# A change to a kernel

A Trainium2 kernel in raw Bass. Each change is traced through the code before it is run; then its result is given, and at the end why.

## The inputs

From the reference program:

~~~python
kernel_name = 'mk_adj_ffn_d2_adj_r2_2b304d'
~~~

The reference program's inputs, by name, type and shape:

~~~text
x: float32 [8192, 128]
adj: int32 [8192, 8192]
L0_gnn_W: float32 [128, 128]
L0_gnn_a: float32 [256, 1]
L0_ffn_W_gat: float32 [128, 16]
L0_ffn_att_src: float32 [4, 4]
L0_ffn_att_dst: float32 [4, 4]
L0_ffn_b_gat: float32 [16]
L0_ffn_ln_gamma: float32 [16]
L0_ffn_ln_beta: float32 [16]
L0_ffn_W1: float32 [4, 128, 256]
L0_ffn_b1: float32 [4, 256]
L0_ffn_W2: float32 [4, 256, 128]
L0_ffn_b2: float32 [4, 128]
L0_ffn_edge_index: int32 [2, 524288]
L1_gnn_W1: float32 [128, 128]
L1_gnn_b1: float32 [128]
L1_gnn_W2: float32 [128, 128]
L1_gnn_Ww: float32 [1, 128]
L1_gnn_bw: float32 [1]
L1_ffn_router_w: float32 [8, 128]
L1_ffn_w1: float32 [8, 341, 128]
L1_ffn_w2: float32 [8, 128, 341]
L1_ffn_w3: float32 [8, 341, 128]
~~~

## The kernel

This version passes the check below. Parts that the changes do not touch are left out, as marked.

~~~python
import math
from contextlib import ExitStack
import concourse.bass as bass
from concourse import mybir
ALU = mybir.AluOpType
ACT = mybir.ActivationFunctionType
AX = mybir.AxisListType
F32 = mybir.dt.float32
BF16 = mybir.dt.bfloat16
I32 = mybir.dt.int32
U16 = mybir.dt.uint16
U8 = mybir.dt.uint8
# ... lines 13 to 26 left out
class Chain:
    def __init__(self, eng, sem):
        self.eng, self.sem, self.n = eng, sem, 0
    def __call__(self, ins):
        self.n += 1
        ins.then_inc(self.sem, 1)
        self.eng.wait_ge(self.sem, self.n)
class Phase:
# ... lines 35 to 48 left out
    def sem(self, name):
        sem = self.nc.alloc_semaphore(f"{self.tag}_{name}")
        self.taken.append(sem.num)
        return sem
    def sems(self, *names):
        return [self.sem(n) for n in names]
# ... lines 55 to 78 left out
def project_edges(nc, ident, x, X, W_gat, att_src, att_dst, XT, tab, tab_out, rows):
# ... lines 80 to 86 left out
    with Phase(nc, "pj1") as ph:
# ... lines 88 to 97 left out
        x_in = [ph.sem(f"x_in{q}") for q in range(Q)]
# ... lines 99 to 189 left out
def sort_and_project(nc, ident, edge_index, N, rec, plan, ctl, repeat,
# ... lines 191 to 206 left out
    with Phase(nc, "sort") as ph:
# ... lines 208 to 214 left out
        with Phase(nc, "pack") as pk:
# ... lines 216 to 269 left out
            raw_in = [pk.sem(f"raw_in{k}") for k in range(NR)]
            pk_out = [pk.sem(f"pk_out{k}") for k in range(2)]
# ... lines 272 to 283 left out
            x_in = [pk.sem(f"x_in{k}") for k in range(4)]
            h_out = [pk.sem(f"h_out{k}") for k in range(2)]
# ... lines 286 to 591 left out
        with Phase(nc, "bucket") as pb:
# ... lines 593 to 616 left out
            raw_in = [pb.sem(f"raw_in{k}") for k in range(NRB)]
            pk_out = [pb.sem(f"pk_out{k}") for k in range(2)]
# ... lines 619 to 626 left out
            with nc.Block() as block:
# ... lines 628 to 660 left out
                def _(sp):
# ... lines 662 to 667 left out
                    with sp.Fori(0, fills) as i:
                        sp.dma_start(slots[:, bass.ds(i * (FILL * NF), FILL * NF), :], empty[:]).then_inc(fill_out, 16)
                    groups = sp.value_load(ctl[0:1, 2:3], min_val=1, max_val=CE // GB)
                    with sp.Fori(0, groups) as i:
                        sp.wait_ge(placed, i + 1)
                        sp.sem_inc(passed, 1)
                        sp.dma_start(plan[:, bass.ds(i * GB, GB), :], recs[:, bass.ds(i * GB, GB), :]).then_inc(plan_out, 16)
# ... lines 675 to 682 left out
                def _(dve):
# ... lines 684 to 689 left out
                    def hots(out, i):
                        return nc.vector.tensor_tensor(out, tile_no[:], partB[:, bass.ds(i * GB, GB)].unsqueeze(1).to_broadcast([P, NF, GB]), ALU.is_equal)
# ... lines 692 to 711 left out
                    with dve.Fori(0, groups) as i:
                        step = LoopSteps(dve, dve_step, first + 8 + i * EDGE)
                        cols = bass.ds(i * GB, GB)
# ... lines 715 to 731 left out
                    with dve.Fori(0, same_groups) as i:
                        for b in range(2):
                            dve.wait_ge(same_counted, 2 * i + b + 1)
                            cols = bass.ds(i * GC + b * HC, GC)
# ... lines 736 to 759 left out
                    pack(range(FIRST))
                    pe.wait_ge(held_ok, 1)
                    nc.tensor.matmul(BASE[:, 0, 0:NF], tri[:], held[:], start=True, stop=True)
                    nc.tensor.matmul(BASE[:, 1, 0:NF], ones[:], held[:], start=True, stop=True).then_inc(base_ok, 1)
                    pack(range(FIRST, UNITS))
                    with pe.Fori(0, same_groups) as i:
                        for b in range(2):
                            pe.wait_ge(same_hot, 2 * i + b + 1)
                            for c in range(GC):
                                ins = nc.tensor.matmul(HISTC[:, 0:NF], OPC[b][:, :, c], OFC[b][:, :, c], start=False, stop=False, skip_group_check=True)
                            ins.then_inc(same_counted, 1)
                    nc.tensor.matmul(HISTC[:, 0:NF], zero[:], zero[:, 0:NF], start=False, stop=True, skip_group_check=True).then_inc(same_ok, 1)
def scatter_records(nc, pool, ph, rec, plan, ctl):
    HC = 8
    GROUP = 2 * HC
    LAST = rec.shape[0] - 1
    ahead = ph.sbuf("ahead", [P, GROUP, 3], I32)
    part = [ph.sbuf(f"part{h}", [P, HC, 3], I32) for h in range(2)]
    ahead_in, copied, passed = ph.sem("ahead_in"), ph.sem("part_copied"), ph.sem("scat_passed")
    scat = [ph.sem(f"scat{h}") for h in range(2)]
    groups = pool.value_load(ctl[0:1, 0:1], min_val=2, max_val=(plan.shape[1] - GROUP) // GROUP)
    pool.dma_start(ahead[:], plan[:, 0:GROUP, :]).then_inc(ahead_in, 16)
    def group(i):
        pool.wait_ge(ahead_in, i * 16 + 16)
        pool.sem_inc(passed, 1)
        for h in range(2):
            if not isinstance(i, int):
                pool.wait_ge(scat[h], i * (16 * HC))
                pool.sem_inc(passed, 1)
            nc.gpsimd.tensor_copy(part[h][:], ahead[:, h * HC:(h + 1) * HC, :]).then_inc(copied, 1)
            pool.wait_ge(copied, 2 * i + h + 1)
            pool.sem_inc(passed, 1)
            if h:
                pool.dma_start(ahead[:], plan[:, bass.ds((i + 1) * GROUP, GROUP), :]).then_inc(ahead_in, 16)
            for c in range(HC):
                pool.indirect_dma_start(rec, bass.IndirectOffsetOnAxis(ap=part[h][:, c, 2:3], axis=0),
                                        part[h][:, c, 0:2], None, bounds_check=LAST, oob_is_err=False).then_inc(scat[h], 16)
    group(0)
    with pool.Fori(1, groups) as i:
        group(i)
    scattered = pool.snap(groups * (16 * HC))
    loaded = pool.snap(groups * 16 + 16)
    for h in range(2):
        pool.wait_ge(scat[h], scattered)
        pool.sem_inc(passed, 1)
    pool.wait_ge(ahead_in, loaded)
    pool.sem_inc(passed, 1)
def one_hots_across(nc, off_hot, part_hot, value, off, part, NF, GC):
    return (nc.vector.tensor_tensor(off_hot[:], value[:, 0:NF, :], off.unsqueeze(1).to_broadcast([P, NF, GC]), ALU.is_equal),
            nc.vector.tensor_tensor(part_hot[:], value[:], part.unsqueeze(1).to_broadcast([P, P, GC]), ALU.is_equal))
def top_two(nc, step, score, left, sel, best, free):
    NE = score.shape[2]
    T = score.shape[1]
    src = score
    for k in range(2):
        step(nc.vector.tensor_reduce(best[:, k, :], src, AX.X, ALU.max))
        step(nc.vector.tensor_tensor(sel[k], src, best[:, k, :].unsqueeze(2).to_broadcast([P, T, NE]), ALU.is_equal))
        step(nc.vector.memset(free, 1.0))
        for e in range(NE):
            step(nc.vector.tensor_tensor(sel[k][:, :, e], sel[k][:, :, e], free, ALU.mult))
            if e < NE - 1:
                step(nc.vector.tensor_tensor(free, free, sel[k][:, :, e], ALU.subtract))
        if k == 0:
            step(nc.vector.scalar_tensor_tensor(out=left, in0=sel[0], scalar=-LOW, in1=score, op0=ALU.mult, op1=ALU.add))
            src = left
def edge_gates(nc, ident, rec, tab, tab_out, rows, ctl, repeat, b_gat, ln_gamma, ln_beta, G, XT, W1, b1, W2, b2, y, YB, y_in):
    N, TW = tab.shape
    NE = G.shape[2]
    HE = b_gat.shape[0]
    NH = HE // NE
    T = N // P
    VW = NH + HE
    CK = 16
    RG = T // CK
    MOST = rec.shape[0] // (P * T)
    rv = rec.rearrange("(p c) k -> p c k", p=P)
    D, HID = W1.shape[1], W1.shape[2]
    K = HID // P
    NG = N // BANK
    GQ = BANK // P
# ... lines 840 to 845 stand in the diff
        near = ph.sbuf("near", [P, T, 3 * NH], BF16)
        ext = ph.sbuf("ext", [P, 2 * NH])
        levels = ph.sbuf("levels", [1, 1], I32)
        offs = ph.sbuf("offs", [1, 1], I32)
        shift = ph.sbuf("shift", [P, 1])
        agg = ph.sbuf("agg", [P, T, HE])
        todo = ph.sbuf("todo", [P, T, NH])
        lastrow = ph.sbuf("lastrow", [P, TW])
        par = ph.sbuf("par", [P, 3, HE])
        RC = [ph.sbuf(f"RC{k}", [P, CK, 2], I32) for k in range(RG)]
        rc_in = [ph.sem(f"rc_in{k}") for k in range(RG)]
        with Phase(nc, "pre") as pp:
            rest = pp.sbuf("rest", [P, T, NH])
            col = pp.sbuf("col", [2 * NH, 1])
            diag = pp.sbuf("diag", [2 * NH, 2 * NH])
            one8 = pp.sbuf("one8", [2 * NH, P])
            lev = pp.sbuf("lev", [1, NH + 1])
            PS = pp.psum("ps", [P, 2, BANK])
            dve_step, ext_ok, turned, diag_ok, all_ok = pp.sems("dve_step", "ext_ok", "turned", "diag_ok", "all_ok")
            with nc.Block() as block:
                @block.sync
                def _(sp):
                    sp.dma_start(RC[0][:], rv[:, 0:CK, :]).then_inc(rc_in[0], 16)
                @block.vector
                def _(dve):
                    step = Chain(dve, dve_step)
                    step(nc.vector.tensor_reduce(ext[:, 0:NH], a_src.rearrange("p t h -> p h t"), AX.X, ALU.max))
                    step(nc.vector.tensor_reduce(ext[:, NH:2 * NH], a_src.rearrange("p t h -> p h t"), AX.X, ALU.min))
                    step(nc.vector.tensor_scalar(ext[:, NH:2 * NH], ext[:, NH:2 * NH], -1.0, None, ALU.mult))
                    step(nc.vector.memset(one8[:], 1.0))
                    dve.sem_inc(ext_ok, 1)
                    step(nc.vector.tensor_copy(near[:, :, 0:NH], a_dst))
                    step(nc.vector.tensor_tensor(rest[:], a_dst, near[:, :, 0:NH], ALU.subtract))
                    step(nc.vector.tensor_copy(near[:, :, NH:2 * NH], rest[:]))
                    dve.wait_ge(turned, 1)
                    step(nc.vector.tensor_reduce(col[:], PS[0:2 * NH, 0, 0:P], AX.X, ALU.max))
                    step(nc.vector.tensor_scalar(diag[:], ident[0:2 * NH, 0:2 * NH], col[:], None, ALU.mult))
                    dve.sem_inc(diag_ok, 1)
                    step(nc.vector.tensor_tensor(rest[:], rest[:], near[:, :, NH:2 * NH], ALU.subtract))
                    step(nc.vector.tensor_copy(near[:, :, 2 * NH:3 * NH], rest[:]))
                    step(nc.vector.memset(agg[:], 0.0))
                    step(nc.vector.memset(todo[:], 1.0))
                    step(nc.vector.memset(shift[:], LEVEL))
                    step(nc.vector.memset(offs[:], 0))
                    dve.wait_ge(all_ok, 1)
                    step(nc.vector.tensor_copy(ext[:], PS[:, 1, 0:2 * NH]))
                    step(nc.vector.tensor_tensor(lev[:, 0:NH], ext[0:1, 0:NH], ext[0:1, NH:2 * NH], ALU.add))
                    step(nc.vector.tensor_reduce(lev[:, NH:NH + 1], lev[:, 0:NH], AX.X, ALU.max))
                    step(nc.vector.tensor_scalar(lev[:, NH:NH + 1], lev[:, NH:NH + 1], 1.0, 1.0 / LEVEL, ALU.add, ALU.mult))
                    step(nc.vector.tensor_scalar(lev[:, NH:NH + 1], lev[:, NH:NH + 1], 1.0, float(MOST_LEVELS), ALU.add, ALU.min))
                    step(nc.vector.tensor_copy(levels[:], lev[:, NH:NH + 1]))
                @block.tensor
                def _(pe):
                    pe.wait_ge(ext_ok, 1)
                    nc.tensor.transpose(PS[0:2 * NH, 0, 0:P], ext[:], ident[:]).then_inc(turned, 1)
                    pe.wait_ge(diag_ok, 1)
                    nc.tensor.matmul(PS[:, 1, 0:2 * NH], one8[:], diag[:], start=True, stop=True).then_inc(all_ok, 1)
        with Phase(nc, "edges") as pr:
            GT = [pr.sbuf(f"GT{k}", [P, CK, TW]) for k in range(RG)]
            node_no = pr.sbuf("node_no", [P, P])
            identB = pr.sbuf("identB", [P, P], BF16)
            OH = [pr.sbuf(f"OH{k}", [P, CK, P], BF16) for k in range(RG)]
            OHT = pr.sbuf("OHT", [P, CK, P], BF16)
            VP = pr.sbuf("VP", [P, CK, 3, VW], BF16)
            df = pr.sbuf("df", [P, CK])
            adv = pr.sbuf("adv", [P, CK, NH])
            lim = pr.sbuf("lim", [P, CK, NH])
            most = pr.sbuf("most", [P, CK, NH])
            lg = pr.sbuf("lg", [P, CK, NH])
            z = pr.sbuf("z", [P, CK, NH])
            val = pr.sbuf("val", [P, CK, VW])
            rem = pr.sbuf("rem", [P, CK, VW])
            red = [pr.sbuf(f"red{k}", [P, HK, VW]) for k in range(2)]
            acc = pr.sbuf("acc", [P, T, VW])
            nz = pr.sbuf("nz", [P, T, 2, NH])
            ny = pr.sbuf("ny", [P, 2, T, NH])
            den = pr.sbuf("den", [P, T, NH])
            good = pr.sbuf("good", [P, T, NH])
            A = YB[2][:].rearrange("p e (c w) -> p (e c w)", c=4).rearrange("p (k t e) -> p k t e", k=2, t=T)
            b2f = YB[3][:, 0, :].rearrange("p (e d) -> p e d", e=NE)
            b2lo = YB[3][:, 1:3, :].rearrange("p k (e d) -> p k e d", e=NE)
            up = pr.sbuf("up", [P, NE, HID])
            down = pr.sbuf("down", [P, NE, K, D])
            b1col = pr.sbuf("b1col", [P, NE, K])
            b2part = pr.sbuf("b2part", [P, NE, D], BF16)
            b2s = pr.sbuf("b2s", [P, NE, GQ, D], BF16)
            oneB = pr.sbuf("oneB", [P, P], BF16)
            HH = [[YB[0][:, b * K + k, :] for k in range(K)] for b in range(2)]
            YS = [YB[1][:, e, :] for e in range(NE)]
            HP = pr.psum("hp", [P, K, BANK])
            YP = pr.psum("yp", [P, BANK])
            TB = [pr.psum(f"tb{h}", [P, HK * P], BF16) for h in range(2)]
            LK = pr.psum("lk", [P, BANK])
            OUT = [pr.psum(f"out{h}", [P, BANK]) for h in range(2)]
            level_ok, oh_ok, turned, oht_ok, lk_ok, lk_read, z_ok, w_ok, gt_read, vp_ok, sc_ok, acc_ok = pr.sems(
                "level_ok", "oh_ok", "turned", "oht_ok", "lk_ok", "lk_read", "z_ok", "w_ok", "gt_read", "vp_ok", "sc_ok", "acc_ok")
            dve_step, node_ok, node_exp, passed, counted, last_in, id_ok = pr.sems(
                "dve_step", "node_ok", "node_exp", "passed", "counted", "last_in", "id_ok")
            w_in, b2_clear, b2_in, b2_ok, h_ok, hid_ok, y_ok, y_used = pr.sems(
                "w_in", "b2_clear", "b2_in", "b2_ok", "h_ok", "hid_ok", "y_ok", "y_used")
            y_out = [pr.sem(f"y_out{e}") for e in range(NE)]
            gt_in = [pr.sem(f"gt_in{k}") for k in range(RG)]
            START, IN_CHUNK, AHEAD, AT_END = 11, 20, 13, 12
            far = 1 << 21
            def rounds_of(eng):
                return eng.value_load(ctl[0:1, 1:2], min_val=LEAD + 1, max_val=MOST)
            def levels_of(eng):
                return eng.value_load(levels[0:1, 0:1], min_val=1, max_val=MOST_LEVELS)
            def begin(eng, l):
                eng.wait_ge(level_ok, l + 1)
                eng.sem_inc(passed, 1)
                return eng.value_load(offs[0:1, 0:1], min_val=0, max_val=far)
            with nc.Block() as block:
                @block.sync
                def _(sp):
                    def load(first, g, k):
                        sp.wait_ge(gt_read, k + 1)
                        sp.sem_inc(passed, 1)
                        sp.dma_start(RC[g][:], rv[:, first, :]).then_inc(rc_in[g], 16)
                    sp.wait_ge(b2_clear, 1)
                    for r in range(NB2):
                        sp.dma_start(b2f[32 * r:32 * r + 1, :, :], b2.rearrange("(o e) d -> o e d", o=1)).then_inc(b2_in, 16)
                    sp.dma_start(up[:], W1.rearrange("e c h -> c e h")).then_inc(w_in, 16)
                    for k in range(K):
                        sp.dma_start(down[:, :, k, :], W2[:, k * P:(k + 1) * P, :].rearrange("e h c -> h e c")).then_inc(w_in, 16)
                    for e in range(NE):
                        for k in range(K):
                            sp.dma_start(b1col[:, e, k:k + 1], b1[e, k * P:(k + 1) * P].rearrange("(h o) -> h o", o=1)).then_inc(w_in, 16)
                    sp.wait_ge(tab_out, 16)
                    sp.dma_start(lastrow[:], tab[N - 1:N, :].to_broadcast([P, TW])).then_inc(last_in, 16)
                    for k, v in enumerate((b_gat, ln_gamma, ln_beta)):
                        sp.dma_start(par[:, k, :], v.rearrange("(o c) -> o c", o=1).to_broadcast([P, HE])).then_inc(last_in, 16)
                    before = sp.value_load(ctl[0:1, 5:6], min_val=LEAD, max_val=MOST - 1)
                    n = levels_of(sp)
                    with sp.Fori(0, n) as l:
                        off = begin(sp, l)
                        with sp.Fori(0, before) as r:
                            for g in range(RG):
                                load(bass.ds(r * T + (g + 1) * CK, CK), (g + 1) % RG, (off + r) * RG + g + 1)
                        end = off + before
                        for g in range(RG - 1):
                            load(bass.ds(before * T + (g + 1) * CK, CK), g + 1, end * RG + g + 1)
                        load(slice(0, CK), 0, end * RG + RG)
                    total = begin(sp, n)
                    sp.wait_ge(rc_in[0], total * 16 + 16)
                    sp.sem_inc(passed, 1)
                @block.gpsimd
                def _(pool):
                    nc.gpsimd.iota(node_no[:], pattern=[[1, P]], base=0, channel_multiplier=0,
                                   allow_small_or_imprecise_dtypes=True).then_inc(counted, 1)
                    pool.wait_ge(tab_out, 16)
                    rounds = rounds_of(pool)
                    n = levels_of(pool)
                    with pool.Fori(0, n) as l:
                        off = begin(pool, l)
                        with pool.Fori(0, rounds) as r:
                            for g in range(RG):
                                pool.wait_ge(gt_read, (off + r) * RG + g + 1)
                                pool.sem_inc(passed, 1)
# ... lines 1005 to 1010 stand in the diff
                def _(dve):
                    rounds = rounds_of(dve)
                    step = LoopSteps(dve, dve_step)
                    now = step.now
                    nc.vector.memset(b2f, 0.0).then_inc(b2_clear, 1)
                    nc.vector.tensor_copy(identB[:], ident[:]).then_inc(id_ok, 1)
                    now(nc.vector.memset(acc[:], 0.0))
                    dve.sem_inc(gt_read, RG)
                    dve.sem_inc(lk_read, 1)
                    dve.sem_inc(acc_ok, 1)
                    dve.sem_inc(level_ok, 1)
                    def one_hots(g):
                        now(nc.vector.tensor_copy(df[:], RC[g][:, :, 0]))
                        now(nc.vector.tensor_tensor(OH[g][:], node_no[:].unsqueeze(1).to_broadcast([P, CK, P]),
                                                    df[:].unsqueeze(2).to_broadcast([P, CK, P]), ALU.is_equal))
                        dve.sem_inc(oh_ok, 1)
                    def gather_sums(g, seen):
                        dve.wait_ge(sc_ok, seen)
                        dve.sem_inc(passed, 1)
                        for h in range(2):
                            o = g * CK + h * HK
                            now(nc.vector.tensor_reduce(red[h][:], OUT[h][:, 0:HK * 3 * VW].rearrange("p (c k v) -> p c v k", c=HK, k=3), AX.X, ALU.add))
                            now(nc.vector.tensor_tensor(acc[:, o:o + HK, :], acc[:, o:o + HK, :], red[h][:], ALU.add))
                        dve.sem_inc(acc_ok, 1)
                    dve.wait_ge(counted, 1)
                    dve.wait_ge(rc_in[0], 16)
                    one_hots(0)
                    dve.wait_ge(b2_in, 16 * NB2)
                    now(nc.vector.tensor_copy(b2part[:], b2f))
                    now(nc.vector.tensor_tensor(b2lo[:, 0], b2f, b2part[:], ALU.subtract))
                    step(nc.vector.tensor_copy(b2part[32:64], b2lo[32:64, 0]))
                    now(nc.vector.tensor_copy(b2part[64:P], b2lo[64:P, 0]))
                    now(nc.vector.tensor_tensor(b2lo[64:P, 1], b2lo[64:P, 0], b2part[64:P], ALU.subtract))
                    now(nc.vector.tensor_copy(b2part[64:P], b2lo[64:P, 1]))
                    now(nc.vector.tensor_copy(b2s[:], b2part[:].unsqueeze(2).to_broadcast([P, NE, GQ, D])))
                    now(nc.vector.memset(oneB[:], 1.0))
                    dve.sem_inc(b2_ok, 1)
                    assert step.n == START, step.n
                    def heads(x):
                        return x.rearrange("p c (h e) -> p c h e", h=NH)
                    def over(x):
                        return x.unsqueeze(3).to_broadcast([P, x.shape[1], NH, NE])
                    def among(x, n):
                        return x.unsqueeze(1).to_broadcast([P, n, x.shape[1]])
                    n = levels_of(dve)
                    with dve.Fori(0, n) as l:
                        off = begin(dve, l)
                        step = LoopSteps(dve, dve_step, START + off * (RG * IN_CHUNK) + l * (AHEAD + AT_END))
                        now = step.now
                        dve.wait_ge(last_in, 64)
                        now(nc.vector.tensor_tensor(nz[:, :, 0, :], a_src, a_dst, ALU.add))
                        now(nc.vector.tensor_tensor(nz[:, :, 1, :], a_dst, among(lastrow[:, HE:HE + NH], T), ALU.add))
                        now(nc.vector.tensor_tensor(ny[:, 0], a_dst, among(ext[:, 0:NH], T), ALU.add))
                        now(nc.vector.scalar_tensor_tensor(out=ny[:, 1], in0=ny[:, 0], scalar=0.2, in1=ny[:, 0], op0=ALU.mult, op1=ALU.max))
                        now(nc.vector.scalar_tensor_tensor(out=nz[:], in0=nz[:], scalar=0.2, in1=nz[:], op0=ALU.mult, op1=ALU.max))
                        now(nc.vector.tensor_scalar(ny[:, 1], ny[:, 1], shift[:], None, ALU.subtract))
                        now(nc.vector.tensor_tensor(nz[:], nz[:], ny[:, 1].unsqueeze(2).to_broadcast([P, T, 2, NH]), ALU.subtract))
                        now(nc.vector.tensor_scalar(nz[:], nz[:], LEVEL, None, ALU.min))
                        dve.sem_inc(node_ok, 1)
                        dve.wait_ge(node_exp, l + 1)
                        dve.sem_inc(passed, 1)
                        own, twin = nz[:, :, 0, :], nz[:, :, 1, :]
                        now(nc.vector.tensor_tensor(twin, twin, repeat[:].unsqueeze(2).to_broadcast([P, T, NH]), ALU.mult))
                        now(nc.vector.tensor_tensor(den[:], own, twin, ALU.add))
                        now(nc.vector.tensor_tensor(heads(A[:, 0]), heads(rows[:, :, 0:HE]), over(own), ALU.mult))
                        now(nc.vector.tensor_tensor(heads(A[:, 1]), over(twin), heads(among(lastrow[:, 0:HE], T)), ALU.mult))
                        now(nc.vector.tensor_tensor(A[:, 0], A[:, 0], A[:, 1], ALU.add))
                        assert step.n == AHEAD, step.n
                        dve.sem_inc(passed, 1)
                        with dve.Fori(0, rounds) as r:
                            step = LoopSteps(dve, dve_step, START + AHEAD + (off + r) * (RG * IN_CHUNK) + l * (AHEAD + AT_END))
                            now = step.now
                            for g in range(RG):
                                k = (off + r) * RG + g
                                dve.wait_ge(lk_ok, k + 2)
                                dve.sem_inc(passed, 1)
                                now(nc.vector.tensor_reduce(adv[:], LK[:, 0:CK * 3 * NH].rearrange("p (c k h) -> p c h k", c=CK, k=3), AX.X, ALU.add))
                                dve.sem_inc(lk_read, 1)
                                now(nc.vector.tensor_tensor(lim[:], adv[:], among(ext[:, 0:NH], CK), ALU.add))
                                now(nc.vector.scalar_tensor_tensor(out=most[:], in0=lim[:], scalar=0.2, in1=lim[:], op0=ALU.mult, op1=ALU.max))
                                now(nc.vector.tensor_scalar(most[:], most[:], shift[:], None, ALU.subtract))
                                dve.wait_ge(gt_in[g], (off + r) * (16 * CK) + 16 * CK)
                                dve.sem_inc(passed, 1)
                                now(nc.vector.tensor_tensor(lg[:], GT[g][:, :, HE:HE + NH], adv[:], ALU.add))
                                now(nc.vector.scalar_tensor_tensor(out=z[:], in0=lg[:], scalar=0.2, in1=lg[:], op0=ALU.mult, op1=ALU.max))
                                now(nc.vector.tensor_tensor(z[:], z[:], most[:], ALU.subtract))
                                now(nc.vector.tensor_scalar(z[:], z[:], LEVEL, None, ALU.min))
                                dve.sem_inc(z_ok, 1)
                                dve.wait_ge(rc_in[(g + 1) % RG], (off + r) * 16 + (16 if g + 1 < RG else 32))
                                dve.sem_inc(passed, 1)
                                one_hots((g + 1) % RG)
                                dve.wait_ge(w_ok, k + 1)
                                dve.sem_inc(passed, 1)
                                now(nc.vector.tensor_tensor(heads(val[:, :, NH:VW]), heads(GT[g][:, :, 0:HE]), over(val[:, :, 0:NH]), ALU.mult))
                                dve.sem_inc(gt_read, 1)
                                now(nc.vector.tensor_copy(VP[:, :, 0, :], val[:]))
                                now(nc.vector.tensor_tensor(rem[:], val[:], VP[:, :, 0, :], ALU.subtract))
                                now(nc.vector.tensor_copy(VP[:, :, 1, :], rem[:]))
                                now(nc.vector.tensor_tensor(rem[:], rem[:], VP[:, :, 1, :], ALU.subtract))
                                now(nc.vector.tensor_copy(VP[:, :, 2, :], rem[:]))
                                dve.sem_inc(vp_ok, 1)
                                gather_sums(g, k + 1)
                            assert step.n == RG * IN_CHUNK, step.n
                        end = off + rounds
                        step = LoopSteps(dve, dve_step, START + AHEAD + end * (RG * IN_CHUNK) + l * (AHEAD + AT_END))
                        now = step.now
                        now(nc.vector.tensor_tensor(den[:], den[:], acc[:, :, 0:NH], ALU.add))
                        now(nc.vector.scalar_tensor_tensor(out=good[:], in0=den[:], scalar=0.5, in1=todo[:], op0=ALU.is_gt, op1=ALU.mult))
                        now(nc.vector.tensor_tensor(todo[:], todo[:], good[:], ALU.subtract))
                        now(nc.vector.tensor_scalar(den[:], den[:], 1e-16, None, ALU.add))
                        now(nc.vector.reciprocal(den[:], den[:]))
                        now(nc.vector.tensor_tensor(den[:], den[:], good[:], ALU.mult))
                        now(nc.vector.tensor_tensor(A[:, 0], A[:, 0], acc[:, :, NH:VW], ALU.add))
                        now(nc.vector.tensor_tensor(heads(A[:, 0]), heads(A[:, 0]), over(den[:]), ALU.mult))
                        now(nc.vector.tensor_tensor(agg[:], agg[:], A[:, 0], ALU.add))
                        now(nc.vector.tensor_scalar(shift[:], shift[:], LEVEL, None, ALU.add))
                        dve.sem_inc(passed, 1)
                        now(nc.vector.tensor_tensor(offs[:], offs[:], ctl[0:1, 1:2], ALU.add))
                        now(nc.vector.memset(acc[:], 0.0))
                        dve.sem_inc(level_ok, 1)
                        assert step.n == AT_END, step.n
                @block.scalar
                def _(act):
                    rounds = rounds_of(act)
                    for e in range(NE):
                        act.sem_inc(y_out[e], 16)
                    act.sem_inc(hid_ok, K)
                    act.sem_inc(y_used, 1)
                    act.sem_inc(oht_ok, 2)
                    def turned_hots(k):
                        act.wait_ge(lk_ok, k + 1)
                        act.sem_inc(passed, 1)
                        for h in range(2):
                            act.wait_ge(turned, k * 2 + h + 1)
                            act.sem_inc(passed, 1)
                            nc.scalar.copy(OHT[:, h * HK:(h + 1) * HK, :].rearrange("p c e -> p (c e)"), TB[h][:]).then_inc(oht_ok, 1)
                    def weights_of(k):
                        act.wait_ge(z_ok, k + 1)
                        act.sem_inc(passed, 1)
                        nc.scalar.activation(val[:, :, 0:NH], z[:], ACT.Exp).then_inc(w_ok, 1)
                    def hidden(u, e):
                        for k in range(K):
                            act.wait_ge(h_ok, u * K + k + 1)
                            act.sem_inc(passed, 1)
                            nc.scalar.activation(HH[e % 2][k], HP[:, k, :], ACT.Gelu, bias=b1col[:, e, k:k + 1]).then_inc(hid_ok, 1)
                    def leave(l, q, u, e):
                        act.wait_ge(y_ok, u + 1)
                        act.sem_inc(passed, 1)
                        act.wait_ge(y_out[e], (l * NG + q) * 16 + 16)
                        act.sem_inc(passed, 1)
                        nc.scalar.copy(YS[e], YP[:]).then_inc(y_used, 1)
                        act.wait_ge(y_used, u + 2)
                        act.sem_inc(passed, 1)
                        act.dma_start(y[q * NE + e + 1], YS[e]).then_inc(y_out[e], 16)
                    act.wait_ge(w_in, 16 * (1 + K + NE * K))
                    n = levels_of(act)
                    with act.Fori(0, n) as l:
                        off = begin(act, l)
                        act.wait_ge(node_ok, l + 1)
                        act.sem_inc(passed, 1)
                        nc.scalar.activation(nz[:], nz[:], ACT.Exp).then_inc(node_exp, 1)
                        with act.Fori(0, LEAD) as r:
                            for g in range(RG):
                                k, q = (off + r) * RG + g, r * RG + g
                                u = (l * NG + q) * NE
                                hidden(u, 0)
# ... lines 1177 to 1183 left out
                        with act.Fori(LEAD, rounds) as r:
                            for g in range(RG):
                                k = (off + r) * RG + g
# ... lines 1187 to 1193 left out
                def _(pe):
                    def hidden(u, e):
                        for k in range(K):
                            pe.wait_ge(hid_ok, u * K + k + 1)
                            pe.sem_inc(passed, 1)
                            nc.tensor.matmul(HP[:, k, :], up[:, e, k * P:(k + 1) * P], XT[:, bass.ds(slab[0] * GQ, GQ), :],
# ... lines 1200 to 1211 left out
                    def look_up(k, g):
# ... lines 1213 to 1222 left out
                        for h in range(2):
                            pe.wait_ge(oht_ok, k * 2 + h + 3)
                            pe.sem_inc(passed, 1)
                            for c in range(h * HK, (h + 1) * HK):
                                ins = nc.tensor.matmul(LK[:, c * 3 * NH:(c + 1) * 3 * NH], OHT[:, c, :], near[:, g * CK + c, :], start=True, stop=True)
                        ins.then_inc(lk_ok, 1)
                    def scatter(k, g):
# ... lines 1230 to 1233 left out
                        for c in range(CK):
# ... lines 1235 to 1244 left out
                    with pe.Fori(0, n) as l:
                        off = begin(pe, l)
                        with pe.Fori(0, LEAD) as r:
                            for g in range(RG):
                                k, q = (off + r) * RG + g, r * RG + g
# ... lines 1250 to 1259 left out
                        with pe.Fori(LEAD, rounds) as r:
                            for g in range(RG):
                                k = (off + r) * RG + g
# ... lines 1263 to 1306 left out
class LoopSteps:
    def __init__(self, eng, sem, base=0):
        self.eng, self.sem, self.base, self.n = eng, sem, base, 0
    def __call__(self, ins):
        self.n += 1
        ins.then_inc(self.sem, 1)
        return self.base + self.n
    def now(self, ins):
        self.eng.wait_ge(self.sem, self(ins))
def attend_leaky(nc, adj, adjT, H, WD, srow, scol, dcol, low, levels, prop, ident, packed_adj, weights, beside):
# ... lines 1317 to 1341 left out
    with Phase(nc, "at0") as ph:
# ... lines 1343 to 1365 left out
        start_ok, sum_ok, sum_out, mean_ok, mean_out, dve_step, passed = ph.sems(
            "start_ok", "sum_ok", "sum_out", "mean_ok", "mean_out", "dve_step", "passed")
# ... lines 1368 to 1371 left out
        in_b = [ph.sem(f"in{b}") for b in range(NR)]
        stored = [ph.sem(f"stored{b}") for b in range(2)]
# ... lines 1374 to 1388 left out
        with nc.Block() as block:
# ... lines 1390 to 1393 left out
            def _(sp):
                def row(i):
                    return srow[bass.ds(i * R, R), :].rearrange("(o c) k -> o (c k)", o=1).to_broadcast([P, R])
# ... lines 1397 to 1472 left out
            def _(dve):
# ... lines 1474 to 1524 left out
                def body(l, i, q, e):
                    step = LoopSteps(dve, dve_step, START + AT_LEVEL + l * (AT_LEVEL + (NB + 1) * IN_BODY) + i * IN_BODY)
                    for v in range(V):
# ... lines 1528 to 1537 left out
                        if v == PROJECT + 3:
                            finish(step, e, bass.ds(i * RT, RT))
# ... lines 1540 to 1614 left out
def attend_route(nc, ident, adjT, X, F, row_w, dcol, low, levels, router_w, slots, tiles):
# ... lines 1616 to 1630 left out
    with Phase(nc, "at1") as ph:
# ... lines 1632 to 1673 left out
        used, fin, dve_step, ev_ok, exp_ok, left_ok, part_ok, split_ok, passed = ph.sems(
            "used", "fin", "dve_step", "ev_ok", "exp_ok", "left_ok", "part_ok", "split_ok", "passed")
        var_ok, sqrt_ok, y_ok, y2_ok, turned, t_out, l_ok, ex_ok, soft_ok, both_ok, rank_ok, routed = ph.sems(
            "var_ok", "sqrt_ok", "y_ok", "y2_ok", "turned", "t_out", "l_ok", "ex_ok", "soft_ok", "both_ok", "rank_ok", "routed")
        table_step = ph.sem("table_step")
        dest_ok, sent, all_sent, rw_in, r_ok, r_out, made, pool_step, count_ok, zeroed = ph.sems(
            "dest_ok", "sent", "all_sent", "rw_in", "r_ok", "r_out", "made", "pool_step", "count_ok", "zeroed")
        in_b = [ph.sem(f"in{b}") for b in range(NBUF)]
        scat = [ph.sem(f"scat{g}") for g in range(GB)]
# ... lines 1683 to 1693 left out
        with nc.Block() as block:
            @block.sync
            def _(sp):
# ... lines 1697 to 1709 left out
                for e in range(NE):
                    n = sp.value_load(cnti[0:1, 0, e:e + 1], min_val=0, max_val=N)
                    sp.dma_start(slots[bass.ds(n + e * REGION, BANK), :].rearrange("(p q) c -> p q c", q=4), zero[:]).then_inc(zeroed, 16)
                sp.wait_ge(zeroed, 16 * (NE + 1))
            @block.gpsimd
            def _(pool):
# ... lines 1716 to 1731 left out
                def body(l, i, q):
                    for g in range(GB):
# ... lines 1734 to 1737 left out
                        for k in range(2):
                            for x in range(QT):
                                pool.indirect_dma_start(slots, bass.IndirectOffsetOnAxis(ap=dest[g][:, k, x:x + 1], axis=0),
# ... lines 1741 to 1828 left out
            def _(dve):
# ... lines 1830 to 1865 left out
                def finish(step, i, q, g, x):
                    t = bass.ds((GB * i + g) * QT + x, 1)
# ... lines 1868 to 1886 left out
                def route(step, i, q, g):
# ... lines 1888 to 1890 left out
                    def line(x):
                        return X[:, bass.ds((GB * i + g) * QT + x, 1), :].rearrange("p a d -> p (a d)")
# ... lines 1893 to 1911 left out
                    own = ids[:, bass.ds((GB * i + g) * QT, QT)]
# ... lines 1913 to 1986 left out
def experts(nc, tag, X, XT, G, hidden, up, down, gate=None, b1=None, b2=None, gates=None, out=None):
# ... lines 1988 to 1995 left out
    with Phase(nc, tag) as ph:
# ... lines 1997 to 2005 left out
        gates_in = ph.sem("gates_in")
        n_in = 0 if gate is not None else NE * K + 1
        with nc.Block() as block:
# ... lines 2009 to 2022 left out
            def _(pe):
                def hidden_part(g, e, k):
# ... lines 2025 to 2028 left out
                    for s, w in enumerate([up] if gate is None else [up, gate]):
                        ins = nc.tensor.matmul(HP[0:n, u % 2, s, :], w[:, e, o:o + n], XT[:, bass.ds(g * GT, GT), :], start=True, stop=True)
# ... lines 2031 to 2071 left out
            def _(dve):
# ... lines 2073 to 2077 left out
                def add(g, e, gx, ex):
# ... lines 2079 to 2081 left out
                    for q in range(GT):
                        t = bass.ds(gx * GT + q, 1)
# ... lines 2084 to 2101 left out
def experts_routed(nc, ident, X, F, hidden, weights, slots, tiles, y, out):
# ... lines 2103 to 2115 left out
    with Phase(nc, "ex1") as ph:
# ... lines 2117 to 2123 left out
        to = [ph.sbuf(f"to{b}", [P, GT], I32) for b in range(B)]
# ... lines 2125 to 2128 left out
        turned, xs_ok, h_ok, silu_ok, hid_ok, y_ok, ys_ok, meta_ok, passed, x_out = ph.sems(
            "turned", "xs_ok", "h_ok", "silu_ok", "hid_ok", "y_ok", "ys_ok", "meta_ok", "passed", "x_out")
        sl_in = [ph.sem(f"sl_in{b}") for b in range(B)]
        wb_in = [ph.sem(f"wb_in{b}") for b in range(B)]
        y_out = [ph.sem(f"y_out{b}") for b in range(B)]
        z_in = [ph.sem(f"z_in{q}") for q in range(NQ)]
        added, sent = ph.sems("added", "sent")
        with nc.Block() as block:
            @block.sync
            def _(sp):
                def load(j, b):
                    r = sp.value_load(tiles[0:1, 1, j], min_val=0, max_val=MOST)
                    sp.dma_start(SL[b][:], slots[bass.ds(r, BANK), :].rearrange("(p q) c -> p q c", q=GT)).then_inc(sl_in[b], 16)
                def fetch(j, b):
                    e = sp.value_load(tiles[0:1, 0, j], min_val=0, max_val=NE - 1)
                    sp.dma_start(WB[b][:], weights[bass.ds(e, 1), :, :].rearrange("a p w -> p (a w)")).then_inc(wb_in[b], 16)
# ... lines 2145 to 2147 left out
                with sp.Fori(0, NI) as i:
                    for b in range(B):
# ... lines 2150 to 2153 left out
                        load(bass.ds((i + 1) * B + b, 1), b)
                        sp.wait_ge(y_ok, i * B + b + 1)
                        sp.sem_inc(passed, 1)
                        fetch(bass.ds((i + 1) * B + b, 1), b)
# ... lines 2158 to 2273 left out
            def _(pool):
                pool.sem_inc(sent, B)
                with pool.Fori(0, NI) as i:
                    for b in range(B):
                        pool.wait_ge(ys_ok, i * B + b + 2)
                        pool.sem_inc(passed, 1)
                        for q in range(GT):
                            pool.indirect_dma_start(y, bass.IndirectOffsetOnAxis(ap=to[b][:, q:q + 1], axis=0),
# ... lines 2282 to 2284 left out
def combine_project(nc, ident, X, F, G, y, YB, y_in, w1, w2, w3, wts, row_w, dcol, low, levels, W1, b1, W2, Ww, bw):
# ... lines 2286 to 2298 left out
    with Phase(nc, "cmb") as ph:
# ... lines 2300 to 2321 left out
        raw_in = [ph.sem(f"raw_in{b}") for b in range(2)]
        w_out = [ph.sem(f"w_out{b}") for b in range(2)]
# ... lines 2324 to 2510 left out
def graph_network(nc, x, adj, L0_gnn_W, L0_gnn_a, L0_ffn_W_gat, L0_ffn_att_src, L0_ffn_att_dst, L0_ffn_b_gat,
# ... lines 2512 to 2534 left out
    with Phase(nc, "top") as top:
# ... lines 2536 to 2557 left out
        with Phase(nc, "f0") as ph:
# ... lines 2559 to 2561 left out
            tab_out = ph.sem("tab_out")
            project_edges(nc, ident, x, X, L0_ffn_W_gat, L0_ffn_att_src, L0_ffn_att_dst, XT, tab, tab_out, rows)
            YB = [ph.sbuf(f"YB{j}", [P, NE0, BANK]) for j in range(8)]
            y_in = [ph.sem(f"y_in{j}") for j in range(8)]
# ... lines 2566 to 2587 left out
~~~

## The check

Each version is built for the chip and then run in the instruction-level simulator with its race detector on. The run must end, and the outputs must be finite and agree with the reference within bounds. A version can fail by a data race, a semaphore race, a deadlock, NaN or inf, wrong values, a read of memory that it has not written, or a refusal by the build. The simulator fills memory that was never written with NaN and refuses most reads of bytes that still belong to an earlier tile.

## Change 1, to the kernel above

~~~diff
--- before.py
+++ after.py
@@ -840,6 +840,7 @@
     NB2 = 3
     LEAD = NG // RG
     HK = CK // 2
+    FLIGHT = 2
     a_src, a_dst = rows[:, :, HE:HE + NH], rows[:, :, HE + NH:TW]
     assert HID == K * P and K == 2 and NE == 4 and RG == 4 and LEAD == 4
     with Phase(nc, "gat") as ph:
@@ -1005,6 +1006,9 @@
                                 pool.wait_ge(rc_in[g], (off + r) * 16 + 16)
                                 pool.sem_inc(passed, 1)
                                 for c in range(CK):
+                                    if c >= FLIGHT:
+                                        pool.wait_ge(gt_in[g], (off + r) * (16 * CK) + 16 * (c - FLIGHT + 1))
+                                        pool.sem_inc(passed, 1)
                                     pool.indirect_dma_start(GT[g][:, c, :], None, tab,
                                                             bass.IndirectOffsetOnAxis(ap=RC[g][:, c, 1:2], axis=0)).then_inc(gt_in[g], 16)
                 @block.vector
~~~

### Trace

1. The diff, hunk by hunk.
   - Hunk 1 adds the Python constant `FLIGHT = 2` in `edge_gates`. It touches no buffer.
   - Hunk 2 works in the gpsimd loop over `c in range(CK)`. It adds a wait on `gt_in[g]` and a `sem_inc(passed, 1)` ahead of each gather with `c >= 2`. Operands and destinations of the gathers stay as they were: `GT[g][:, c, :]` from `tab` through `RC[g][:, c, 1:2]`, each adding 16 to `gt_in[g]`.

2. `FLIGHT` is bound at the head of the function, before the nested gpsimd body that reads it, and no printed line rebinds it. `off` and `r` are the same loop values that the neighbouring `pool.wait_ge(rc_in[g], (off + r) * 16 + 16)` uses. `c` is a Python integer, so `if c >= FLIGHT` is settled at build time. The operand forms are legal by the printed lines.

3. Can the new wait hang? Take `off + r = 0`, `g = 0`, `CK = 16`.
   - c=0 and c=1 issue without a wait.
   - c=2 waits for 16*(2-2+1) = 16, with two gathers issued that together give 32.
   - c=9 waits for 128, with nine issued that give 144.
   - c=15 waits for 224, with fifteen issued that give 240.

   Each threshold is 16 below what is already issued, so every wait is reached. For `off + r = 1` the base is 256 and c=2 waits for 272 with 288 issued. No later instruction is needed, so there is no cycle.

4. Does the base hold at the start of a trip? The gate is `pool.wait_ge(gt_read, (off + r) * RG + g + 1)`. At r=1, g=0 it needs 5. `gt_read` starts at RG = 4, and Vector adds one after `val` is formed from `GT[0]`. That is preceded by `dve.wait_ge(gt_in[g], (off + r) * (16 * CK) + 16 * CK)`, which is 256 at r=0. All sixteen gathers of round 0 have therefore landed before round 1 adds to `gt_in[0]`. The rounds do not mix, and the same line protects `GT[0]` from being overwritten early.

5. Within a round, which increments can meet the c=2 wait? Gathers 0 and 1 are both in flight, and both add to `gt_in[0]`. Nothing stands between their issues. The value 16 can come from gather 0 alone, from gather 1 alone, or from parts of both.

   The Trainium skill's DMA page says that up to sixteen engines post single increments independently. It also says that with two DMAs on one semaphore, a wait for the first one's count can pass before the first has landed. Issue from one gpsimd queue is no cure, since the page gives no completion order across the 16 engines. So the threshold 16 does not name one gather.

6. Does a later line make it unique? At c=3 the wait is for 32. Three gathers are issued by then, and the wait at c=2 only showed that 16 of the first 32 increments had come, from either gather. The 32 can come from 0 and 1, from 0 and 2, or from 1 and 2. At c=15 the value 224 of a possible 240 leaves the same choice. Every one of the 14 waits per chunk has it, from the first trip on. The `passed` increment after the wait orders no gather.

7. Are the other waits on DMA semaphores of this phase of the same kind? `last_in` waits for 64 after four DMAs, `b2_in` for 16 * NB2 after three, and `w_in` for `16 * (1 + K + NE * K)`. All are full totals. `rc_in[g]` and `y_out[e]` have their own semaphore per slot. Vector's `gt_in` wait is a full 256 for the chunk. Only the new wait stops part way with more than one DMA outstanding.

8. Is any data harmed? The gathers write disjoint `GT[g][:, c, :]`, and the wait releases only another such gather. Vector still reads `GT[g]` after the full 256. `RC[g]` is reloaded by sync only after `gt_read`, itself after that full count. So no overlapping access follows and the values should stand. `passed` gains 14 per chunk and no printed line waits on it.

9. Weighing: space, order of data, progress and operands all close. What remains is the throttle wait, which two in-flight gathers on one semaphore can meet in different ways. It is met at the first chunk's c=2 on every schedule. The forecast is a semaphore race reported at `pool.wait_ge(gt_in[g], ...)`. The doubt is whether the detector treats gathers of one gpsimd queue as ordered, which the Trainium skill does not support.

Verdict before the run: it fails with a semaphore race (chance of passing: 14 in 100).

### Result

The version failed with a semaphore race.

~~~text
SemaphoreRace: Pool (I-8037) waits for semaphore $144 edges_gt_in0 >= 16, which can be met by Pool (I-8028) (incremented it to 16) and also by Pool (I-8031) (incremented it to 32): on hardware the wait may pass after either.
~~~

## Trying a fix

Step 5 found this fault. In the message, Pool I-8037 is the `c=2` wait for 16 on `gt_in[0]`. I-8028 and I-8031 are gathers 0 and 1, raising it to 16 and 32. The repair needs thresholds that count every gather already issued.

~~~diff
--- before.py
+++ after.py
@@ -1007,6 +1007,6 @@
                                 pool.sem_inc(passed, 1)
                                 for c in range(CK):
-                                    if c >= FLIGHT:
-                                        pool.wait_ge(gt_in[g], (off + r) * (16 * CK) + 16 * (c - FLIGHT + 1))
+                                    if c >= FLIGHT and c % FLIGHT == 0:
+                                        pool.wait_ge(gt_in[g], (off + r) * (16 * CK) + 16 * c)
                                         pool.sem_inc(passed, 1)
                                     pool.indirect_dma_start(GT[g][:, c, :], None, tab,
~~~

At c=2, 4, up to 14 the wait asks for 32, 64, up to 224 above the base, exactly what the issued gathers give. Later increments are ordered after that wait, so each threshold has one meaning, and at most `FLIGHT` gathers stay outstanding on one `gt_in[g]`. Vector's wait for 256 is unchanged. No semaphore or buffer is added, and nothing unissued is awaited. The small remaining risk is a second fault that the first one hid. Chance of passing: 94 in 100.

The patched version passed the check.

The run confirms that the patched version passes the check; it was not run on a chip. The patch cures the fault, but orders more than two in flight requires: gather 2 now also waits for gather 1, so the overlap between pairs is given up. The cause's "needs thresholds that count every gather already issued" holds for one shared semaphore; a semaphore per in-flight slot would do as well. No other printed wait needs mending.

## Why change 1 failed

The message shows the rule at work: a wait is refused when an increment that it does not count can help to meet it, being ordered neither after the wait nor after the increments that it counts. The skill's DMA page agrees: SWDGE's 16 engines post their increments independently, and two DMAs in flight on one semaphore can fill a wait between them.

The passing kernel also put sixteen gathers on one `gt_in[g]`, but its only printed wait on it was Vector's full 256 per chunk.

In the printed code no buffer is harmed: the early wait releases merely another gather into its own `GT[g][:, c, :]`, and Vector still waited for all 256. The limit of two in flight is what can fail on hardware: parts of gathers 0 and 1 can make up 16, and gather 2 then goes out with both unfinished. The chip was not run.

The trace in hindsight. The forecast was right. Step 5 decided it, and its reading of the c=2 wait is the one that the message prints. Recounted: 128 against 144 at c=9, 224 against 240 at c=15, 272 against 288 in the next round, 14 waits per chunk; all hold. The doubt in step 9, whether gathers of one Pool queue count as ordered, is settled for this wait: the check does not treat the increments of gathers 0 and 1 as ordered. The patched version keeps one semaphore per chunk and passes with 7 waits per chunk, each for all that was issued. Step 7's list leaves out the two printed waits for 16 on `tab_out`, whose increments stand in left-out lines. Step 8's claim that no data is harmed follows from the code but was not run.

To carry over. When a wait is added to throttle DMAs that share a semaphore, compare its threshold with everything issued on that semaphore by then; if it is less than the full count and the increments beyond it are not ordered after those it counts, wait for the full count or give each in-flight slot its own semaphore.
